# A change to a kernel

A Trainium2 kernel in raw Bass. Each change is traced through the code before it is run; then its result is given, and at the end why.

## The inputs

From the reference program:

~~~python
kernel_name = 'mk_adaln_d1_jaxref_r8_5775f3'
_drawn_inputs = setup_inputs
def setup_inputs(seed: int=0):
    np.random.seed(seed)
    _w = jnp.asarray
    def _L0_attn_setup():
        import jax, jax.numpy as jnp
        import numpy as np
        DT = 1.0
        N_HEAD = 16
        key = jax.random.key(seed)
        ks = jax.random.split(key, 10)
        B, T, D = (2, 256, 128)
        s = 1.0 / np.sqrt(D)
        return {'x': jax.random.normal(ks[0], (B, T, D), dtype=jnp.float32), 'Wq': jax.random.uniform(ks[1], (D, D), jnp.float32, -s, s), 'bq': jnp.zeros((D,), jnp.float32), 'Wk': jax.random.uniform(ks[2], (D, D), jnp.float32, -s, s), 'bk': jnp.zeros((D,), jnp.float32), 'Wv': jax.random.uniform(ks[3], (D, D), jnp.float32, -s, s), 'bv': jnp.zeros((D,), jnp.float32), 'Wo': jax.random.uniform(ks[4], (D, D), jnp.float32, -s, s), 'bo': jnp.zeros((D,), jnp.float32), 'alpha': jnp.float32(0.01)}
    _L0_attn_in = _L0_attn_setup()
    def _L0_ffn_setup():
        import jax, jax.numpy as jnp
        import numpy as np
        B, S, D = (2, 256, 128)
        E, K, F = (16, 2, 64)
        FS = 128
        key = jax.random.key(seed)
        ks = jax.random.split(key, 8)
        def w(k, shape, fan_in):
            return jax.random.normal(k, shape, jnp.float32) / np.sqrt(fan_in).astype(np.float32)
        return {'x': jax.random.normal(ks[0], (B, S, D), jnp.float32), 'Wr': w(ks[1], (D, E), D), 'Wg': w(ks[2], (E, D, F), D), 'Wu': w(ks[3], (E, D, F), D), 'Wd': w(ks[4], (E, F, D), F), 'Sg': w(ks[5], (D, FS), D), 'Su': w(ks[6], (D, FS), D), 'Sd': w(ks[7], (FS, D), FS)}
    _L0_ffn_in = _L0_ffn_setup()
    _L0_c = _w((lambda *s: np.random.randn(*s).astype(np.float32) * 0.05)(8, 128))
    _L0_wmod = _w((lambda *s: np.random.randn(*s).astype(np.float32) * 0.05)(128, 6 * 128) * 128 ** (-0.5))
    _d = {'L0_attn_x': _L0_attn_in['x'], 'L0_attn_Wq': _L0_attn_in['Wq'], 'L0_attn_bq': _L0_attn_in['bq'], 'L0_attn_Wk': _L0_attn_in['Wk'], 'L0_attn_bk': _L0_attn_in['bk'], 'L0_attn_Wv': _L0_attn_in['Wv'], 'L0_attn_bv': _L0_attn_in['bv'], 'L0_attn_Wo': _L0_attn_in['Wo'], 'L0_attn_bo': _L0_attn_in['bo'], 'L0_attn_alpha': _L0_attn_in['alpha'], 'L0_ffn_Wr': _L0_ffn_in['Wr'], 'L0_ffn_Wg': _L0_ffn_in['Wg'], 'L0_ffn_Wu': _L0_ffn_in['Wu'], 'L0_ffn_Wd': _L0_ffn_in['Wd'], 'L0_ffn_Sg': _L0_ffn_in['Sg'], 'L0_ffn_Su': _L0_ffn_in['Su'], 'L0_ffn_Sd': _L0_ffn_in['Sd'], 'L0_c': _L0_c, 'L0_wmod': _L0_wmod}
    _x0 = _d['L0_attn_x']
    _d['L0_attn_x'] = jax.random.normal(jax.random.fold_in(jax.random.key(seed), 1), (8, 256, 128), dtype=_x0.dtype)
    del _x0
    return _d
def setup_inputs(seed=0):
    import zlib
    import numpy as np
    out = dict(_drawn_inputs(seed))
    spreads = {'L0_attn_bq': (0.0, 0.8),
     'L0_attn_bk': (0.0, 0.8),
     'L0_attn_bv': (0.0, 0.564),
     'L0_attn_bo': (0.0, 0.313)}
    factors = {'L0_attn_Wq': 8.0,
     'L0_attn_Wk': 8.0,
     'L0_attn_Wv': 8.0,
     'L0_attn_Wo': 3.802,
     'L0_ffn_Wr': 3.323,
     'L0_ffn_Wg': 3.324,
     'L0_ffn_Wu': 3.144,
     'L0_ffn_Wd': 3.139}
    for name, (base, spread) in spreads.items():
        noise = np.random.default_rng([zlib.crc32(name.encode()), seed]).standard_normal(out[name].shape)
        drawn = base * np.exp(spread * noise) if base else spread * noise
        out[name] = jnp.asarray(drawn.astype(out[name].dtype))
    for name, factor in factors.items():
        out[name] = (out[name] * factor).astype(out[name].dtype)
    return out
~~~

## The kernel

This version passes the check below. Parts that the changes do not touch are left out, as marked.

~~~python
from contextlib import ExitStack
import numpy as np
import concourse.bass as bass
from concourse import mybir
F32 = mybir.dt.float32
F32R = mybir.dt.float32r
BF16 = mybir.dt.bfloat16
ALU = mybir.AluOpType
ACT = mybir.ActivationFunctionType
AX_X = mybir.AxisListType.X
P = 128
NB, SEQ, D = 8, 256, 128
HEADS, HD = 16, 8
E, FE, FS = 16, 64, 128
EPS = 1e-5
CHUNK = 512
NCHUNK = NB * SEQ // CHUNK
TT = CHUNK // P
BPC = CHUNK // SEQ
QUAD = 4
NG = HEADS // QUAD
STEPS = BPC * HEADS
QUADS = STEPS // QUAD
SLOTS = 4
VW, VD = 32, 9
NU = E * FE // P + FS // P
# ... lines 27 to 29 left out
RING = 2 * QUAD
SB = QUAD
FR = 5
GU = 4
LAG_D = 5
NEG = -3.0e38
# ... lines 36 to 42 stand in the diff
GA_IN, SB_IN, CB_IN, GB_IN = range(2, 6)
def build(nc, x, c_t, w_first, v_first, w_attn, vecs, alpha, w_r, w_gu, w_d, w_mod, lag, ident, out):
    x_v = x.rearrange("(n p) d -> p n d", p=P)
    out_v = out.rearrange("(n p) d -> p n d", p=P)
    cw_dram = nc.dram_tensor("cw_dram", [NCHUNK, E, CHUNK], F32)
    with ExitStack() as ctx:
# ... lines 49 to 52 left out
        id_f = sb("id_f", [P, P])
        decay = sb("decay", [P, BPC, SEQ])
        alpha_sb, nalpha = sb("alpha_sb", [P, 1]), sb("nalpha", [P, 1])
        wa_sb = sb("wa_sb", [P, 4, D])
        vec_sb = sb("vec_sb", [P, 4])
        wf_sb, vf_sb = sb("wf_sb", [P, 2, P]), sb("vf_sb", [P, 2, 3])
        wr_sb = sb("wr_sb", [P, E])
        wgu_sb = sb("wgu_sb", [P, NU, 2, P])
        wgu_hi = sb("wgu_hi", [P, NU, 2, P], F32R)
        wgu_lo = sb("wgu_lo", [P, NU, 2, P], F32R)
        wd_sb = sb("wd_sb", [P, NU, D])
        wd_hi = sb("wd_hi", [P, NU, D], F32R)
        wd_lo = sb("wd_lo", [P, NU, D], F32R)
        wmod_sb = sb("wmod_sb", [P, 6, D])
        ct_sb, silu_c = sb("ct_sb", [P, NB]), sb("silu_c", [P, NB])
        mod_t = sb("mod_t", [P, 6, NB])
        gate_s, gate_m = sb("gate_s", [P, 2, NB]), sb("gate_m", [P, 2, NB])
        bo2, ga_bo = sb("bo2", [P, 1]), sb("ga_bo", [P, NB])
        nhalf, spare = sb("nhalf", [P, TT]), sb("spare", [P, TT])
        x_all = sb("x_all", [P, NCHUNK * TT, D])
        stats, mv, var_e, rstd = (sb("stats", [P, TT, 6]), sb("mv", [P, TT, 2]),
                                  sb("var_e", [P, TT]), sb("rstd", [P, TT]))
        stats2, mv2, var_e2, rstd2 = (sb("stats2", [P, TT, 6]), sb("mv2", [P, TT, 2]),
                                      sb("var_e2", [P, TT]), sb("rstd2", [P, TT]))
        xn, xn2 = sb("xn", [P, TT, D]), sb("xn2", [P, TT, D])
        nmean, nmr = sb("nmean", [P, TT]), sb("nmr", [P, TT])
        nmean2, nmr2 = sb("nmean2", [P, TT]), sb("nmr2", [P, TT])
        h_t, h2_t = sb("h_t", [P, CHUNK]), sb("h2_t", [P, CHUNK])
# ... lines 81 to 83 left out
        qk_st = sb("qk_st", [P, 2, NG, CHUNK], F32R)
        v_one = sb("v_one", [P, 2, TT * HEADS * VW + 16])
# ... lines 86 to 93 left out
        attn_t, res_t = sb("attn_t", [P, CHUNK]), sb("res_t", [P, CHUNK])
# ... lines 95 to 98 left out
        cw = sb("cw", [P, TT, E])
        cw_t = sb("cw_t", [E, CHUNK])
        cwb = sb("cwb", [P, ROUTED, CHUNK])
        act_hi = sb("act_hi", [P, FR, CHUNK], F32R)
        act_lo = sb("act_lo", [P, FR, CHUNK], F32R)
# ... lines 104 to 114 stand in the diff
            "h2t_ok h2hi_ok h2lo_ok r_done lg_ok top_ok fill_ok ls_ok struck_ok ex_ok zs_ok rz_ok em_ok "
            "cw_ok cwt_done cwt_ok cw_out "
            "gate_done up_done silu_done mul_done act_ok ahi_ok alo_ok down_done yt_ok yx_done "
            "y_added alo_last").split()}
        s_st = [sem(f"stacked{g}") for g in range(NG)]
# ... lines 120 to 126 left out
        def stack_slot(eng, g, slot):
            bq, bk = SLOT_BLOCKS[slot]
            eng.dma_start(qk_st[slot:P:SLOTS, :, g, :].bitcast(F32),
                          qk[32 * g:32 * g + 32, bq:bk + 1:bk - bq, :].bitcast(F32)).then_inc(s_st[g], 16)
        def turn_bank(i, n):
            if i * STEPS + n < NCHUNK * STEPS - PAIR:
                return ps_t[n % PAIR]
            return ps_s[PAIR + n % PAIR]
        def tiles_of(ap):
            return ap[:].rearrange("p (t k) -> p t k", t=TT)
        def seq_cols(b):
# ... lines 138 to 162 stand in the diff
                sp.dma_start(cw_dram[c], cw_t[:]).then_inc(s["cw_out"], 16)
            def weights_in(c, u):
                if c:
                    sp.wait_ge(s["mul_done"], (c - 1) * ROUTED + u + 1)
                for k in range(2):
                    e = 2 * u + k
                    sp.dma_start(cwb[k * FE:k * FE + FE, u, :],
                                 cw_dram[c, e:e + 1, :].to_broadcast([FE, CHUNK])).then_inc(s_cwb[u], 16)
            for c in range(NCHUNK):
# ... lines 172 to 177 stand in the diff
                weights_in(0, u)
            weights_out(1)
            for c in range(NCHUNK):
                for u in range(ROUTED):
                    if c + 1 < NCHUNK:
                        if u == 0:
                            sp.wait_ge(s["cw_out"], 16 * (c + 2))
                        weights_in(c + 1, u)
                    if u == LAG_D + 2 and c:
                        sp.wait_ge(s["y_added"], c)
                        sp.dma_start(out_v[:, (c - 1) * TT:c * TT, :], xs_of(c - 1)).then_inc(s_out, 16)
# ... lines 189 to 191 left out
            for b in range(BPC):
                rows = slice(c * TT + BPC * b, c * TT + BPC * b + BPC)
                sp.wait_ge(s["y_added"], NCHUNK + b)
# ... lines 195 to 197 left out
        def _(pool):
# ... lines 199 to 208 left out
            def shift_of(c, nmean_, rstd_, nmr_, ready, mid, done):
                pool.wait_ge(s[ready], c + 1)
                pool.wait_ge(s[mid], c + 1)
                nc.gpsimd.tensor_tensor(nmr_[:], nmean_[:], rstd_[:], ALU.mult).then_inc(s[done], 1)
            def ln1(c):
                rstd_of(c, mv, var_e, rstd, nmean, "mv_ok", "vare_ok", "rstd_ok", "nmean_ok", "nmr_ok")
                shift_of(c, nmean, rstd, nmr, "rstd_ok", "nmean_ok", "nmr_ok")
# ... lines 216 to 222 left out
            def negdiff(i, q):
                for n in range(QUAD * q, QUAD * q + QUAD):
                    pool.wait_ge(s["ttr_done"], i * STEPS + n + 1)
                    for t in range(BPC):
                        last = nc.gpsimd.tensor_scalar(sc[:, n % RING, t, :], sc[:, n % RING, t, :], -1.0,
                                                       mx[:, n % RING, t:t + 1], ALU.mult, ALU.add)
                    last.then_inc(s["nd_done"], 1)
# ... lines 230 to 246 stand in the diff
                for u in range(NU if i < NCHUNK - 1 else NU - 1):
                    pool.wait_ge(s["ahi_ok"], i * NU + u + 1)
                    nc.gpsimd.tensor_tensor(act_lo[:, (i * NU + u) % FR, :], act[:, (i * NU + u) % FR, :],
                                            act_hi[:, (i * NU + u) % FR, :].bitcast(F32), ALU.subtract).then_inc(s["alo_ok"], 1)
                    if i == 0 and u == 6:
# ... lines 252 to 255 left out
        def _(act_e):
            def affine(dst, src, at, scale, bias):
                return nc.scalar.activation(dst, src, ACT.Identity, bias=bias[:, at:at + 1],
                                            scale=scale[:, at:at + 1])
            def h1(c):
                act_e.wait_ge(s["lnt_done"], c + 1)
                for b in range(BPC):
                    last = affine(h_t[:, seq_cols(b)], ps_m[:, seq_cols(b)], c * BPC + b,
                                  mod_t[:, CA1, :], mod_t[:, SA, :])
                last.then_inc(s["h_ok"], 1)
            def xn_of(c, rstd_, nmr_, dst, ready, done, tiles=range(TT)):
                act_e.wait_ge(s[ready], c + 1)
                for t in tiles:
                    last = nc.scalar.activation(dst[:, t, :], x_all[:, c * TT + t, :], ACT.Identity,
                                                bias=nmr_[:, t:t + 1], scale=rstd_[:, t:t + 1])
                if tiles[-1] == TT - 1:
                    last.then_inc(s[done], 1)
            def qk_hi_of(c, i, ps):
                act_e.wait_ge(s["qk_mm"], c * 2 + i + 1)
                if c and i == 0:
                    act_e.wait_ge(s_st[NG - 1], c * STACK)
                nc.scalar.activation(qk[:, (Q_HI, K_HI)[i], :], ps[:], ACT.Identity,
                                     bias=vec_sb[:, (B_Q, B_K)[i]:(B_Q, B_K)[i] + 1],
                                     scale=1.0).then_inc(s["qk_hi_ok"], 1)
            def v_take(c, ps):
                act_e.wait_ge(s["v_mm"], c + 1)
                if c > 1:
                    act_e.wait_ge(s["pv_done"], (c - 1) * QUADS)
                cells = v_one[:, c % 2, 0:TT * HEADS * VW].rearrange("p (a w) -> p a w", w=VW)
                nc.scalar.activation(cells[:, :, VD:VD + HD], ps[:].rearrange("p (a d) -> p a d", d=HD),
                                     ACT.Copy).then_inc(s["v_ok"], 1)
            def out_t(c, k):
                act_e.wait_ge(s["pv_done"], c * QUADS + 4 * k + 4)
                if 2 * c + k >= 2:
                    act_e.wait_ge(s["c_done"], 2 * c + k - 1)
                nc.scalar.activation(o_t[:, k, :], ps_o[:], ACT.Copy).then_inc(s["ot_ok"], 1)
            def exps(i, q, half):
                for n in range(QUAD * q + PAIR * half, QUAD * q + PAIR * half + PAIR):
                    act_e.wait_ge(s["t_done"], i * STEPS + n + 1)
                    if n % QUAD == 0 and (i or n >= RING):
                        act_e.wait_ge(s["pv_done"], i * QUADS + n // QUAD - 1)
                    nc.scalar.activation(pr[:, n % RING, :, :].rearrange("p a b -> p (a b)"), turn_bank(i, n)[:],
                                         ACT.Exp, scale=-1.0).then_inc(s["exp_done"], 1)
            def attn_take(c):
                act_e.wait_ge(s["at_done"], c + 1)
# ... lines 301 to 306 stand in the diff
            def h2(c):
                act_e.wait_ge(s["ln2t_done"], c + 1)
                if c:
                    act_e.wait_ge(s["h2lo_ok"], c)
                for b in range(BPC):
                    last = affine(h2_t[:, seq_cols(b)], ps_m[:, seq_cols(b)], c * BPC + b,
                                  mod_t[:, CB1, :], mod_t[:, SB_, :])
                last.then_inc(s["h2t_ok"], 1)
            def h2_upper(c):
                act_e.wait_ge(s["h2t_ok"], c + 1)
                nc.scalar.activation(of_chunk(h2_hi, c), h2_t[:], ACT.Copy).then_inc(s["h2hi_ok"], 1)
            def r_take(c):
                act_e.wait_ge(s["r_done"], c + 1)
                if c:
                    act_e.wait_ge(s["struck_ok"], c)
# ... lines 322 to 331 left out
            def split(k):
                if k == 0:
                    act_e.wait_ge(s["ld_ffn"], 48)
                nc.scalar.activation(wgu_hi[:, k, :, :], wgu_sb[:, k, :, :], ACT.Copy)
                nc.scalar.activation(wd_hi[:, k, :], wd_sb[:, k, :], ACT.Copy).then_inc(s["whi_ok"], 1)
# ... lines 337 to 342 left out
            def late(i, q):
                prev, nxt = i > 0, i < NCHUNK - 1
                if q == 0 and i > 1:
                    h2(i - 2)
                if q == 1 and prev:
                    out_t(i - 1, 1)
                if q == 1 and i > 1:
                    r_take(i - 2)
                if q == 2 and nxt:
                    h1(i + 1)
                if q == 3 and nxt:
                    qk_hi_of(i + 1, 0, ps_m)
                if q == 2 and not nxt:
                    attn_take(i - 1)
                if q == 6 and not nxt:
                    h2(i - 1)
                if q == 4 and prev and nxt:
                    gated(i - 1)
                if q == 5:
                    out_t(i, 0)
                if q == 6 and nxt:
                    v_take(i + 1, ps_m)
                if q == (7 if nxt else 5) and i > 1:
                    weights_take(i - 2)
            def chunk(i):
                prev, nxt = i > 0, i < NCHUNK - 1
                for q in range(QUADS):
# ... lines 370 to 382 left out
                        h2_upper(i - 1)
                    if q == (7 if nxt else 5) and prev:
                        xn_of(i - 1, rstd2, nmr2, xn2, "nmr2_ok", "xn2_ok")
                    if q == 1 and nxt:
# ... lines 387 to 413 stand in the diff
            r_take(NCHUNK - 2)
            exps(NCHUNK - 1, QUADS - 1, 1)
            router_exp(NCHUNK - 2)
            def upper(i, u):
                act_e.wait_ge(s["act_ok"], i * NU + u + 1)
                if i * NU + u >= FR:
                    act_e.wait_ge(s["down_done"], i * NU + u + 1 - FR)
                nc.scalar.activation(act_hi[:, (i * NU + u) % FR, :], act[:, (i * NU + u) % FR, :], ACT.Copy).then_inc(s["ahi_ok"], 1)
            def affine_y(c, b):
                at = c * BPC + b
                return nc.scalar.activation(y_t[:, seq_cols(b)], ps_y[c % 2][:, seq_cols(b)], ACT.Identity,
                                            scale=mod_t[:, GB, at:at + 1])
            def y_gated(c):
                act_e.wait_ge(s["down_done"], c * NU + NU)
# ... lines 428 to 431 left out
            for i in range(NCHUNK):
                for u in range(NU):
                    act_e.wait_ge(s["gate_done"], i * NU + u + 1)
                    n = i * NU + u
                    gate = ps_gu[2 * n % GU]
# ... lines 437 to 472 left out
            act_e.wait_ge(s["down_done"], NCHUNK * NU)
# ... lines 474 to 476 left out
        def _(dve):
            def ln_stats(c, st, sem_st):
                for t in range(TT):
                    last = nc.vector.bn_stats(st[:, t, :], x_all[:, c * TT + t, :])
                last.then_inc(s[sem_st], 1)
            def ln_mean(c, st, mv_, sem_st, sem_mv):
                dve.wait_ge(s[sem_st], c + 1)
# ... lines 484 to 495 stand in the diff
                nc.vector.scalar_tensor_tensor(qk[:, (Q_LO, K_LO)[i], :], ps[:], bias,
                                               qk[:, (Q_HI, K_HI)[i], :].bitcast(F32), ALU.add,
                                               ALU.subtract).then_inc(s["qk_lo_ok"], 1)
            def norm(c, k):
                heads = ps_m[:].rearrange("p (a w) -> p a w", w=VW)[:, :, 0:2 * VD].rearrange(
                    "p a (l w) -> p a l w", l=2)
                dve.wait_ge(s["c_done"], 2 * c + k + 1)
                nc.vector.reciprocal(rsum[:], heads[:, :, :, HD]).then_inc(s["rs_ok"], 1)
# ... lines 504 to 506 left out
                nc.vector.tensor_tensor(attn[:, :, 2 * k:2 * k + 2, :], heads[:, :, :, 0:HD],
                                        rsum[:].unsqueeze(3).to_broadcast([P, TT * QUAD, 2, HD]),
                                        ALU.mult).then_inc(s["norm_ok"], 1)
# ... lines 510 to 550 left out
            def head(i, n):
                dve.wait_ge(s["s_done"], i * STEPS + n + 1)
                if i or n >= RING:
                    dve.wait_ge(s["t_done"], i * STEPS + n - RING + 1)
                for t in range(BPC):
                    last = nc.vector.tensor_tensor_reduce(
                        sc[:, n % RING, t, :], ps_s[n % SB][:, t * SEQ:t * SEQ + SEQ], decay[:, t, :],
                        1.0, NEG, ALU.mult, ALU.max, mx[:, n % RING, t:t + 1])
                last.then_inc(s["ttr_done"], 1)
# ... lines 560 to 570 left out
            def split(k):
                dve.wait_ge(s["whi_ok"], k + 1)
                nc.vector.tensor_tensor(wgu_lo[:, k, :, :], wgu_sb[:, k, :, :],
                                        wgu_hi[:, k, :, :].bitcast(F32), ALU.subtract)
                nc.vector.tensor_tensor(wd_lo[:, k, :], wd_sb[:, k, :], wd_hi[:, k, :].bitcast(F32),
                                        ALU.subtract).then_inc(s["wlo_ok"], 1)
# ... lines 577 to 585 left out
            def late(i, q):
                prev, nxt = i > 0, i < NCHUNK - 1
                if q == 0 and nxt:
                    if not prev:
                        dve.wait_ge(s["ld_x"], 16)
                    ln_stats(i + 1, stats, "stats_ok")
                    ln_mean(i + 1, stats, mv, "stats_ok", "mv_ok")
                if q == 5 and nxt:
                    qk_lo_of(i + 1, 1, ps_m)
                if q == (6 if nxt else 4) and prev:
                    ln_stats(i - 1, stats2, "stats2_ok")
                    ln_mean(i - 1, stats2, mv2, "stats2_ok", "mv2_ok")
                if q == 7 and not nxt:
                    h2_lo_of(i - 1)
                    route_a(i - 1)
                    route_b(i - 1)
                if i > 1:
                    if q == 1:
                        h2_lo_of(i - 2)
                    if q == 2:
                        route_a(i - 2)
                        route_b(i - 2)
# ... lines 608 to 665 stand in the diff
                dve.wait_ge(s["yx_done"], c + 1)
                nc.vector.tensor_tensor(xs_of(c), xs_of(c), ps_x[:].rearrange("p (t d) -> p t d", t=TT),
                                        ALU.add).then_inc(s["y_added"], 1)
            c = NCHUNK - 1
            for i in range(NCHUNK):
                for u in range(NU):
                    n, r = i * NU + u, (i * NU + u) % FR
                    gate, up = ps_gu[2 * n % GU], ps_gu[(2 * n + 1) % GU]
                    dve.wait_ge(s["up_done"], n + 1)
                    if u < ROUTED:
                        dve.wait_ge(s_cwb[u], 32 * (i + 1))
                        nc.vector.tensor_tensor(gate_u[:, n % 2, :], up[:], cwb[:, u, :],
                                                ALU.mult).then_inc(s["mul_done"], 1)
# ... lines 679 to 715 left out
        def _(pe):
            def mm(o, l, r, start=True, stop=True, check=True, transpose=False):
                return nc.tensor.matmul(o, l, r, start=start, stop=stop, skip_group_check=not check,
                                        is_transpose=transpose or None)
# ... lines 720 to 725 left out
            def lnt(c):
                pe.wait_ge(s["xn_ok"], c + 1)
                transpose4(ps_m, xn).then_inc(s["lnt_done"], 1)
            def project(c, i, ps):
                pe.wait_ge(s["h_ok"], c + 1)
                mm(ps[:], wa_sb[:, (W_Q, W_K)[i], :], h_t[:]).then_inc(s["qk_mm"], 1)
            def project_v(c, ps):
                pe.wait_ge(s["h_ok"], c + 1)
                for t in range(TT):
                    last = mm(ps[:, t * P:t * P + P], h_t[:, t * P:t * P + P], wa_sb[:, W_V, :])
                last.then_inc(s["v_mm"], 1)
# ... lines 737 to 743 stand in the diff
                    pe.wait_ge(s["ttr_done"], i * STEPS + QUAD * q)
                for t in range(BPC):
                    for j in range(QUAD):
                        rows, q0 = slice(32 * j, 32 * j + 32), b * SEQ + t * P
                        last = mm(ps_s[j][:, t * SEQ:t * SEQ + SEQ], qk_st[rows, 0, g, q0:q0 + P],
                                  qk_st[rows, 1, g, b * SEQ:b * SEQ + SEQ])
                        if t == BPC - 1:
                            last.then_inc(s["s_done"], 1)
            def turn(i, q, half):
                for n in range(QUAD * q + PAIR * half, QUAD * q + PAIR * half + PAIR):
# ... lines 754 to 756 left out
                    for kt in range(BPC):
                        for qt in range(BPC):
                            at = kt * SEQ + qt * P
                            last = mm(turn_bank(i, n)[:, at:at + P], sc[:, n % RING, qt, kt * P:kt * P + P], id_f[:],
                                      transpose=True)
                    last.then_inc(s["t_done"], 1)
            def values(i, q):
                g, b = q // BPC, q % BPC
# ... lines 765 to 771 stand in the diff
                    for j in range(QUAD):
                        cell = (((b * BPC + kt) * NG + g) * QUAD + j) * VW + VD * (1 - g % 2)
                        last = mm(ps_o[VW * j:VW * j + VW, b * SEQ:b * SEQ + SEQ],
                                  v_one[:, i % 2, cell:cell + VW], pr[:, (QUAD * q + j) % RING, kt, :],
                                  start=q % 4 == 0 and kt == 0, stop=q % 4 == 3 and kt == BPC - 1, check=False)
                last.then_inc(s["pv_done"], 1)
            def by_token(c, k):
                pe.wait_ge(s["ot_ok"], 2 * c + k + 1)
                transpose4(ps_m, o_t[:, k, :].rearrange("p (t k) -> p t k", t=TT)).then_inc(s["c_done"], 1)
            def attn_turn(c):
                pe.wait_ge(s["norm_ok"], 2 * c + 2)
                transpose4(ps_m, attn[:].rearrange("p (t j) g d -> p t (j g d)", t=TT)).then_inc(s["at_done"], 1)
            def project_o(c):
                pe.wait_ge(s["at_ok"], c + 1)
                mm(ps_m[:], wa_sb[:, W_O, :], attn_t[:]).then_inc(s["wo_done"], 1)
# ... lines 787 to 832 left out
            def late(i, q):
# ... lines 834 to 865 left out
                if q == 4 and i and nxt:
                    pe.wait_ge(s["qk_lo_ok"], 2 * i + 3)
                    project_o(i - 1)
                if q == 6 and nxt:
                    if i:
                        pe.wait_ge(s["x2_ok"], i)
                    else:
                        pe.wait_ge(s["qk_lo_ok"], 4)
# ... lines 874 to 876 left out
                    weights_turn(i - 2)
            def chunk(i):
                for q in range(QUADS):
                    if i or q:
                        scores(i, q)
# ... lines 882 to 922 stand in the diff
            values(NCHUNK - 1, QUADS - 2)
            turn(NCHUNK - 1, QUADS - 1, 1)
            pe.wait_ge(s["wlo_ok"], NU)
            def part(i, u, half, done):
# ... lines 927 to 929 left out
                mm(dst[:], wgu_hi[:, u, half, :], lo, start=False).then_inc(s[done], 1)
# ... lines 931 to 997 left out
def kernel(**inputs):
# ... lines 999 to 1005 left out
    w_gu = np.stack([by_unit(a["Wg"], a["Sg"]), by_unit(a["Wu"], a["Su"])], axis=2)
    w_d = np.concatenate([a["Wd"].reshape(E // 2, P, D), a["Sd"].reshape(1, P, D)]).transpose(1, 0, 2)
# ... lines 1008 to 1010 left out
    feature, slot = rows // 32 * HD + rows % 32 // SLOTS, rows % SLOTS
    w_first = np.stack([a["Wq"][feature].T, a["Wk"][feature].T], axis=1)
    low = np.array(SLOT_BLOCKS)[slot]
    masks = [(low[:, 0] == Q_LO).astype(np.float32), (low[:, 1] == K_LO).astype(np.float32)]
    v_first = np.stack([np.stack([a[b][feature], m, np.where(m, a[b][feature], 0).astype(np.float32)], axis=1)
                        for b, m in (("bq", masks[0]), ("bk", masks[1]))], axis=1)
    w_attn = np.stack([a["Wq"].T, a["Wk"].T, a["Wv"].T, by_slot(a["Wo"].T)], axis=1)
    vecs = np.stack([a["bq"], a["bk"], by_slot(a["bv"]), a["bo"]], axis=1)
    tok = np.arange(SEQ)
    lag = np.abs(tok[:, None] - tok[None, :]).astype(np.float32).reshape(BPC, P, SEQ).transpose(1, 0, 2)
    ident = np.eye(P, dtype=np.float32)
# ... lines 1022 to 1035 left out
~~~

## The check

Each version is built for the chip and then run in the instruction-level simulator with its race detector on. The run must end, and the outputs must be finite and agree with the reference within bounds. A version can fail by a data race, a semaphore race, a deadlock, NaN or inf, wrong values, a read of memory that it has not written, or a refusal by the build. The simulator fills memory that was never written with NaN and refuses most reads of bytes that still belong to an earlier tile.

## Change 1, to the kernel above

~~~diff
--- before.py
+++ after.py
@@ -36,7 +36,7 @@
 HUGE = 3.0e38
 Q_HI, Q_LO, K_LO, K_HI = range(4)
 SLOT_BLOCKS = ((Q_HI, K_HI), (Q_HI, K_LO), (Q_LO, K_HI), (Q_LO, K_LO))
-SPLITS = ((), (0,), (1,), (2, 3), (4,), (5, 6), (7, 8), ())
+SPLITS = ((0, 2), (0, 3), (0, 4), (0, 5), (0, 6), (1, 2), (1, 3), (1, 4), (2, 3))
 W_Q, W_K, W_V, W_O = range(4)
 B_Q, B_K, B_V, B_O = range(4)
 SA, CA1, SB_, CB1, GA, GB = range(6)
@@ -104,11 +104,12 @@
         y_t = res_t
         bank = [ctx.enter_context(nc.psum_tensor(f"bank{i}", [P, CHUNK], F32)) for i in range(8)]
         ps_s, ps_t, ps_o, ps_m = bank[0:SB], bank[SB:SB + 2], bank[6], bank[7]
+        ps_first = (*ps_t, ps_m, ps_o)
         ps_gu, ps_y, ps_x = bank[0:GU], bank[GU:GU + 2], bank[6]
         ps_turned = (ps_x, ps_m)
         s = {n: sem(n) for n in (
-            "ld_x0 ld_x ld_mod ld_mod_b ld_first ld_attn ld_decay ld_ffn nalpha_ok decay_raw decay_ok silu_ok modt_mm modt_ok modb_mm modb_ok "
-            "first_mm first_hi first_ok bo_mm bo_ok gate_a gate_b gate_c gate_ok gabo_ok vone_ok pool_init lg_init whi_ok wlo_ok "
+            "ld_x0 ld_x0b ld_ct ld_x ld_mod ld_mod_b ld_first ld_attn ld_decay ld_ffn nalpha_ok decay_raw decay_ok silu_ok modt_mm modt_ok modb_mm modb_ok "
+            "stats_a mv_a vare_a rstd_a xn_a lnt_a h_a warm_ok first_mm first_hi first_ok bo_mm bo_ok gate_a gate_b gate_c gate_ok gabo_ok vone_ok pool_init lg_init whi_ok wlo_ok "
             "stats_ok mv_ok vare_ok rstd_ok nmean_ok nmr_ok xn_ok lnt_done h_ok qk_mm qk_hi_ok qk_lo_ok v_mm v_ok "
             "s_done ttr_done nd_done t_done exp_done pv_done ot_ok c_done rs_ok norm_ok "
             "at_done at_ok wo_done rt_ok rx_done x2_ok stats2_ok mv2_ok vare2_ok rstd2_ok nmean2_ok nmr2_ok xn2_ok ln2t_done "
@@ -138,25 +139,33 @@
             return slice(b * SEQ, b * SEQ + SEQ)
         @block.sync
         def _(sp):
-            sp.dma_start(x_all[:, 0:TT, :], x_v[:, 0:TT, :]).then_inc(s["ld_x0"], 16)
-            for ap, dram in ((ct_sb[:], c_t), (wmod_sb[:, SA:CA1 + 1, :], w_mod[:, SA:CA1 + 1, :])):
-                sp.dma_start(ap, dram).then_inc(s["ld_mod"], 16)
-            sp.dma_start(wmod_sb[:, GA_IN:, :], w_mod[:, GA_IN:, :]).then_inc(s["ld_mod_b"], 16)
-            for ap, dram in ((id_f[:], ident), (wf_sb[:], w_first), (vf_sb[:], v_first)):
-                sp.dma_start(ap, dram).then_inc(s["ld_first"], 16)
-            for ap, dram in ((wa_sb[:], w_attn), (vec_sb[:], vecs)):
-                sp.dma_start(ap, dram).then_inc(s["ld_attn"], 16)
-            for ap, dram in ((decay[:], lag), (alpha_sb[:], alpha.to_broadcast([P, 1]))):
-                sp.dma_start(ap, dram).then_inc(s["ld_decay"], 16)
-            sp.dma_start(x_all[:, TT:, :], x_v[:, TT:, :]).then_inc(s["ld_x"], 16)
-            for ap, dram in ((wr_sb[:], w_r), (wgu_sb[:], w_gu), (wd_sb[:], w_d)):
-                sp.dma_start(ap, dram).then_inc(s["ld_ffn"], 16)
+            def load(ap, dram, done):
+                sp.dma_start(ap, dram).then_inc(s[done], 16)
+            load(x_all[:, 0:BPC, :], x_v[:, 0:BPC, :], "ld_x0")
+            load(ct_sb[:], c_t, "ld_ct")
+            load(wmod_sb[:, SA:CA1 + 1, :], w_mod[:, SA:CA1 + 1, :], "ld_mod")
+            load(id_f[:], ident, "ld_first")
+            load(x_all[:, BPC:TT, :], x_v[:, BPC:TT, :], "ld_x0b")
+            load(wf_sb[:], w_first, "ld_first")
+            load(alpha_sb[:], alpha.to_broadcast([P, 1]), "ld_decay")
+            load(decay[:], lag, "ld_decay")
+            load(vf_sb[:], v_first, "ld_first")
+            load(wmod_sb[:, GA_IN:, :], w_mod[:, GA_IN:, :], "ld_mod_b")
+            load(wa_sb[:], w_attn, "ld_attn")
+            load(vec_sb[:], vecs, "ld_attn")
+            load(x_all[:, TT:, :], x_v[:, TT:, :], "ld_x")
             def stack(c, g):
-                if g == (0 if c else 1):
-                    sp.wait_ge(s["qk_lo_ok"], c * 2 + 2)
                 if c:
+                    if g == 0:
+                        sp.wait_ge(s["qk_lo_ok"], c * 2 + 2)
                     sp.wait_ge(s["s_done"], (c - 1) * STEPS + 8 * g + 8)
-                for slot in range(SLOTS):
+                    for slot in range(SLOTS):
+                        stack_slot(sp, g, slot)
+                    return
+                for slot, (done, count) in ((0, ("qk_hi_ok", 2)), (2, ("qk_lo_ok", 1)),
+                                            (1, ("qk_lo_ok", 2)), (3, ("qk_lo_ok", 2))):
+                    if g == 1:
+                        sp.wait_ge(s[done], count)
                     stack_slot(sp, g, slot)
             def weights_out(c):
                 sp.wait_ge(s["cwt_ok"], c + 1)
@@ -172,6 +181,9 @@
                 for g in range(NG):
                     if c or g:
                         stack(c, g)
+                if c == 0:
+                    for ap, dram in ((wr_sb[:], w_r), (wgu_sb[:], w_gu), (wd_sb[:], w_d)):
+                        load(ap, dram, "ld_ffn")
             weights_out(0)
             sp.wait_ge(s["cw_out"], 16)
             for u in range(ROUTED):
@@ -230,17 +242,28 @@
             def chunk(i):
                 for q in range(QUADS):
                     negdiff(i, q)
-                    if q == 0 and i < NCHUNK - 1:
+                    if q == (0 if i else 1) and i < NCHUNK - 1:
                         ln1(i + 1)
+                    if i == 0 and q == 0:
+                        clear_v(1)
                     if q == (4 if i == NCHUNK - 1 else 6) and i:
                         ln2(i - 1)
-            pool.wait_ge(s["pool_init"], 1)
-            nc.gpsimd.memset(v_one[:], 0.0).then_inc(s["pool_init"], 1)
-            pool.wait_ge(s["pool_init"], 2)
-            for k in range(2):
+            def root_first(tiles_, ready, mid, done):
+                pool.wait_ge(s[ready], 1)
+                nc.gpsimd.tensor_scalar(var_e[:, tiles_], mv[:, tiles_, 1], 1.0, EPS, ALU.mult, ALU.add).then_inc(s[mid], 1)
+                pool.wait_ge(s[mid], 1)
+                nc.gpsimd.tensor_tensor(rstd[:, tiles_], var_e[:, tiles_], nhalf[:, tiles_], ALU.pow).then_inc(s[done], 1)
+            def clear_v(k):
+                nc.gpsimd.memset(v_one[:, k, :], 0.0).then_inc(s["pool_init"], 1)
+                pool.wait_ge(s["pool_init"], k + 2)
                 cells = v_one[:, k, 0:TT * HEADS * VW].rearrange("p (a w) -> p a w", w=VW)
                 nc.gpsimd.memset(cells[:, :, VD + HD:VD + HD + 1], 1.0).then_inc(s["vone_ok"], 1)
-            ln1(0)
+            pool.wait_ge(s["pool_init"], 1)
+            root_first(slice(0, BPC), "mv_a", "vare_a", "rstd_a")
+            root_first(slice(BPC, TT), "mv_ok", "vare_ok", "rstd_ok")
+            nc.gpsimd.tensor_scalar(nmean[:], mv[:, :, 0], -1.0, None, ALU.mult).then_inc(s["nmean_ok"], 1)
+            shift_of(0, nmean, rstd, nmr, "rstd_ok", "nmean_ok", "nmr_ok")
+            clear_v(0)
             for i in range(NCHUNK):
                 chunk(i)
             for i in range(NCHUNK):
@@ -301,6 +324,8 @@
                 nc.scalar.activation(attn_t[:], ps_m[:], ACT.Copy).then_inc(s["at_ok"], 1)
             def gated(c):
                 act_e.wait_ge(s["wo_done"], c + 1)
+                if c == 0:
+                    act_e.wait_ge(s["gabo_ok"], 1)
                 for b in range(BPC):
                     last = affine(res_t[:, seq_cols(b)], ps_m[:, seq_cols(b)], c * BPC + b, mod_t[:, GA, :], ga_bo)
                 last.then_inc(s["rt_ok"], 1)
@@ -387,27 +412,33 @@
                         xn_of(i + 1, rstd, nmr, xn, "nmr_ok", "xn_ok")
                     if q == 3 and i > 1:
                         router_exp(i - 2)
-                    if not prev:
-                        for k in SPLITS[q]:
-                            split(k)
-            act_e.wait_ge(s["ld_mod"], 32)
+                    if (i, q) in SPLITS:
+                        split(SPLITS.index((i, q)))
+            act_e.wait_ge(s["ld_ct"], 16)
             nc.scalar.activation(silu_c[:], ct_sb[:], ACT.Silu).then_inc(s["silu_ok"], 1)
             act_e.wait_ge(s["pool_init"], 1)
             nc.scalar.activation(spare[:], nhalf[:], ACT.Exp)
+            def h_first(b, ready, done):
+                act_e.wait_ge(s[ready], 1)
+                affine(h_t[:, seq_cols(b)], ps_first[2 + b][:, 0:SEQ], b, mod_t[:, CA1, :],
+                       mod_t[:, SA, :]).then_inc(s[done], 1)
+            def first_hi(b):
+                for k in range(2):
+                    act_e.wait_ge(s["first_mm"], 2 * b + k + 1)
+                    nc.scalar.activation(act_hi[:, k, seq_cols(b)], ps_first[2 * b + k][:, 0:SEQ], ACT.Identity,
+                                         bias=vf_sb[:, k, 2:3], scale=vf_sb[:, k, 1:2]).then_inc(s["first_hi"], 1)
             act_e.wait_ge(s["modt_ok"], 2)
-            h1(0)
+            h_first(0, "lnt_a", "h_a")
             act_e.wait_ge(s["ld_decay"], 32)
             act_e.wait_ge(s["nalpha_ok"], 1)
             nc.scalar.activation(decay[:], decay[:], ACT.Exp, scale=nalpha[:, 0:1]).then_inc(s["decay_raw"], 1)
-            for k in range(2):
-                act_e.wait_ge(s["first_mm"], k + 1)
-                nc.scalar.activation(act_hi[:, k, :], ps_t[k][:], ACT.Identity, bias=vf_sb[:, k, 2:3],
-                                     scale=vf_sb[:, k, 1:2]).then_inc(s["first_hi"], 1)
-            qk_hi_of(0, 0, ps_m)
-            qk_hi_of(0, 1, ps_o)
-            act_e.wait_ge(s["vone_ok"], 2)
-            v_take(0, ps_t[0])
-            act_e.wait_ge(s["gabo_ok"], 1)
+            first_hi(0)
+            h_first(1, "lnt_done", "h_ok")
+            first_hi(1)
+            qk_hi_of(0, 0, ps_t[0])
+            qk_hi_of(0, 1, ps_t[1])
+            act_e.wait_ge(s["vone_ok"], 1)
+            v_take(0, ps_m)
             for i in range(NCHUNK):
                 chunk(i)
             exps(NCHUNK - 1, QUADS - 1, 0)
@@ -484,12 +515,6 @@
                 for t in range(TT):
                     last = nc.vector.bn_aggr(mv_[:, t, :], st[:, t, :])
                 last.then_inc(s[sem_mv], 1)
-            def ln_apply0():
-                dve.wait_ge(s["rstd_ok"], 1)
-                for t in range(TT):
-                    last = nc.vector.tensor_scalar(xn[:, t, :], x_all[:, t, :], mv[:, t, 0:1], rstd[:, t:t + 1],
-                                                   ALU.subtract, ALU.mult)
-                last.then_inc(s["xn_ok"], 1)
             def qk_lo_of(c, i, ps):
                 dve.wait_ge(s["qk_hi_ok"], c * 2 + i + 1)
                 bias = vec_sb[:, (B_Q, B_K)[i]:(B_Q, B_K)[i] + 1]
@@ -608,58 +633,83 @@
                     if q == 4:
                         route_c(i - 2)
             def chunk(i):
-                for q in range(1 if i == 0 else 0, QUADS):
+                for q in range(3 if i == 0 else 0, QUADS):
                     head(i, QUAD * q)
                     early(i, q)
                     for n in range(QUAD * q + 1, QUAD * q + QUAD):
                         head(i, n)
                     late(i, q)
-                    if i == 0:
-                        for k in SPLITS[q - 1]:
-                            split(k)
-            dve.wait_ge(s["ld_x0"], 16)
-            ln_stats(0, stats, "stats_ok")
-            ln_mean(0, stats, mv, "stats_ok", "mv_ok")
+                    if (i, q - 1) in SPLITS:
+                        split(SPLITS.index((i, q - 1)))
+            nc.vector.memset(attn_t[:], 0.0).then_inc(s["warm_ok"], 1)
+            def stats_first(tiles_, loaded, st_done, done):
+                dve.wait_ge(s[loaded], 16)
+                for t in tiles_:
+                    last = nc.vector.bn_stats(stats[:, t, :], x_all[:, t, :])
+                last.then_inc(s[st_done], 1)
+                dve.wait_ge(s[st_done], 1)
+                for t in tiles_:
+                    last = nc.vector.bn_aggr(mv[:, t, :], stats[:, t, :])
+                last.then_inc(s[done], 1)
+            def xn_first(tiles_, ready, done):
+                dve.wait_ge(s[ready], 1)
+                for t in tiles_:
+                    last = nc.vector.tensor_scalar(xn[:, t, :], x_all[:, t, :], mv[:, t, 0:1], rstd[:, t:t + 1],
+                                                   ALU.subtract, ALU.mult)
+                last.then_inc(s[done], 1)
+            def first_lo(b, k):
+                dve.wait_ge(s["first_hi"], 2 * b + k + 1)
+                nc.vector.scalar_tensor_tensor(qk_st[:, k, 0, seq_cols(b)], ps_first[2 * b + k][:, 0:SEQ], vf_sb[:, k, 0:1],
+                                               act_hi[:, k, seq_cols(b)].bitcast(F32), ALU.add,
+                                               ALU.subtract).then_inc(s["first_ok"], 1)
+            stats_first(range(0, BPC), "ld_x0", "stats_a", "mv_a")
+            stats_first(range(BPC, TT), "ld_x0b", "stats_ok", "mv_ok")
+            xn_first(range(0, BPC), "rstd_a", "xn_a")
             dve.wait_ge(s["modt_mm"], 1)
             nc.vector.tensor_copy(mod_t[:, SA, :], ps_s[0][:, 0:NB]).then_inc(s["modt_ok"], 1)
             nc.vector.tensor_scalar(mod_t[:, CA1, :], ps_s[0][:, NB:2 * NB], 1.0, None, ALU.add).then_inc(s["modt_ok"], 1)
-            ln_apply0()
+            xn_first(range(BPC, TT), "rstd_ok", "xn_ok")
             dve.wait_ge(s["ld_decay"], 32)
             nc.vector.tensor_scalar(nalpha[:], alpha_sb[:], -1.0, None, ALU.mult).then_inc(s["nalpha_ok"], 1)
+            first_lo(0, 0)
+            first_lo(0, 1)
+            dve.wait_ge(s["decay_raw"], 1)
+            nc.vector.tensor_scalar(decay[:], decay[:], float(HD) ** -0.5, None, ALU.mult).then_inc(s["decay_ok"], 1)
             dve.wait_ge(s["modb_mm"], 1)
-            nc.vector.tensor_copy(mod_t[:, SB_, :], ps_s[1][:, 0:NB]).then_inc(s["modb_ok"], 1)
-            nc.vector.tensor_scalar(mod_t[:, CB1, :], ps_s[1][:, NB:2 * NB], 1.0, None, ALU.add).then_inc(s["modb_ok"], 1)
+            nc.vector.tensor_copy(mod_t[:, SB_, :], ps_m[:, 0:NB]).then_inc(s["modb_ok"], 1)
+            nc.vector.tensor_scalar(mod_t[:, CB1, :], ps_m[:, NB:2 * NB], 1.0, None, ALU.add).then_inc(s["modb_ok"], 1)
             gate = mod_t[:, GA:GB + 1, :]
-            nc.vector.tensor_copy(gate, ps_s[1][:, 2 * NB:4 * NB].rearrange("p (m b) -> p m b", m=2)).then_inc(s["gate_a"], 1)
+            nc.vector.tensor_copy(gate, ps_m[:, 2 * NB:4 * NB].rearrange("p (m b) -> p m b", m=2)).then_inc(s["gate_a"], 1)
+            dve.wait_ge(s["lg_init"], 1)
+            dve.wait_ge(s["decay_ok"], 1)
+            head(0, 0)
+            head(0, 1)
+            first_lo(1, 0)
+            first_lo(1, 1)
+            head(0, 2)
+            qk_lo_of(0, 0, ps_t[0])
+            head(0, 3)
+            qk_lo_of(0, 1, ps_t[1])
+            dve.wait_ge(s["bo_mm"], 1)
+            nc.vector.tensor_tensor(bo2[:], ps_o[:, 0:1], vec_sb[:, B_O:B_O + 1], ALU.add).then_inc(s["bo_ok"], 1)
+            head(0, 4)
+            head(0, 5)
+            late(0, 0)
+            head(0, 6)
+            head(0, 7)
             dve.wait_ge(s["gate_a"], 1)
             nc.vector.tensor_scalar(gate_s[:], gate, 0.0, 2.0, ALU.is_ge, ALU.mult).then_inc(s["gate_b"], 1)
             dve.wait_ge(s["gate_b"], 1)
             nc.vector.tensor_scalar(gate_s[:], gate_s[:], -1.0, None, ALU.add).then_inc(s["gate_b"], 1)
             dve.wait_ge(s["gate_b"], 2)
             nc.vector.tensor_tensor(gate_m[:], gate, gate_s[:], ALU.mult).then_inc(s["gate_c"], 1)
+            for n in range(2 * QUAD, 3 * QUAD):
+                head(0, n)
             dve.wait_ge(s["gate_c"], 1)
             nc.vector.scalar_tensor_tensor(gate, gate_m[:], 0.25, gate_s[:], ALU.max, ALU.mult).then_inc(s["gate_ok"], 1)
-            for k in range(2):
-                dve.wait_ge(s["first_hi"], k + 1)
-                nc.vector.scalar_tensor_tensor(qk_st[:, k, 0, :], ps_t[k][:], vf_sb[:, k, 0:1],
-                                               act_hi[:, k, :].bitcast(F32), ALU.add,
-                                               ALU.subtract).then_inc(s["first_ok"], 1)
-            dve.wait_ge(s["bo_mm"], 1)
-            nc.vector.tensor_tensor(bo2[:], ps_s[2][:, 0:1], vec_sb[:, B_O:B_O + 1], ALU.add).then_inc(s["bo_ok"], 1)
-            dve.wait_ge(s["decay_raw"], 1)
-            nc.vector.tensor_scalar(decay[:], decay[:], float(HD) ** -0.5, None, ALU.mult).then_inc(s["decay_ok"], 1)
-            dve.wait_ge(s["lg_init"], 1)
-            dve.wait_ge(s["decay_ok"], 1)
-            head(0, 0)
-            qk_lo_of(0, 0, ps_m)
-            head(0, 1)
-            qk_lo_of(0, 1, ps_o)
-            for n in range(2, QUAD):
-                head(0, n)
             dve.wait_ge(s["bo_ok"], 1)
             dve.wait_ge(s["gate_ok"], 1)
             nc.vector.tensor_scalar(ga_bo[:], mod_t[:, GA, :], bo2[:, 0:1], None, ALU.mult).then_inc(s["gabo_ok"], 1)
-            late(0, 0)
             for i in range(NCHUNK):
                 chunk(i)
             def y_add(c):
@@ -737,7 +787,7 @@
             def scores(i, q):
                 g, b = q // BPC, q % BPC
                 if i == 0 and g == 0:
-                    pe.wait_ge(s["first_ok"], 2)
+                    pe.wait_ge(s["first_ok"], 2 * b + 2)
                 elif b == 0:
                     pe.wait_ge(s_st[g], (i if g == 0 else i + 1) * STACK)
                 if i or q:
@@ -765,7 +815,7 @@
                 pe.wait_ge(s["exp_done"], i * STEPS + QUAD * q + QUAD)
                 if q == 0:
                     pe.wait_ge(s["v_ok"], i + 1)
-                    pe.wait_ge(s["qk_lo_ok"], 2)
+                    pe.wait_ge(s["bo_ok"], 1)
                 if q % 4 == 0 and (i or q):
                     pe.wait_ge(s["ot_ok"], 2 * i + q // 4)
                 for kt in range(BPC):
@@ -882,41 +932,60 @@
                     early(i, q)
                     if q:
                         if i == 0 and q == 1:
-                            pe.wait_ge(s["v_ok"], 1)
+                            pe.wait_ge(s["qk_lo_ok"], 2)
                         turn(i, q - 1, 0)
                     elif i:
                         turn(i - 1, QUADS - 1, 0)
+                    if q > 1:
+                        values(i, q - 2)
+                    elif i:
+                        values(i - 1, QUADS - 2 + q)
                     late(i, q)
                     if q:
                         turn(i, q - 1, 1)
                     elif i:
                         turn(i - 1, QUADS - 1, 1)
-                    if q > 1:
-                        values(i, q - 2)
-                    elif i:
-                        values(i - 1, QUADS - 2 + q)
-            pe.wait_ge(s["ld_mod"], 32)
+                    if i == 0 and q == 1:
+                        pe.wait_ge(s["bo_ok"], 1)
+                        for k in range(2):
+                            mm(ps_o[:], attn_t[:, 0:P], attn_t[:])
+            pe.wait_ge(s["warm_ok"], 1)
+            for k in range(6):
+                mm(ps_o[:, 0:P], attn_t[:, 0:P], attn_t[:, 0:P])
+            pe.wait_ge(s["ld_mod"], 16)
             pe.wait_ge(s["silu_ok"], 1)
             for k, m in enumerate((SA, CA1)):
                 last = mm(ps_s[0][:, k * NB:k * NB + NB], wmod_sb[:, m, :], silu_c[:])
             last.then_inc(s["modt_mm"], 1)
+            def lnt_first(b, ready, done):
+                pe.wait_ge(s[ready], 1)
+                for t in range(BPC * b, BPC * b + BPC):
+                    last = mm(ps_first[2 + b][:, t % BPC * P:t % BPC * P + P], xn[:, t, :], id_f[:], transpose=True)
+                last.then_inc(s[done], 1)
+            def first(b, k):
+                mm(ps_first[2 * b + k][:, 0:SEQ], wf_sb[:, k, :], h_t[:, seq_cols(b)]).then_inc(s["first_mm"], 1)
+            pe.wait_ge(s["ld_first"], 48)
+            lnt_first(0, "xn_a", "lnt_a")
+            pe.wait_ge(s["h_a"], 1)
+            first(0, 0)
+            first(0, 1)
+            lnt_first(1, "xn_ok", "lnt_done")
             pe.wait_ge(s["ld_mod_b"], 16)
             for k, m in enumerate((SB_IN, CB_IN, GA_IN, GB_IN)):
-                last = mm(ps_s[1][:, k * NB:k * NB + NB], wmod_sb[:, m, :], silu_c[:])
+                last = mm(ps_m[:, k * NB:k * NB + NB], wmod_sb[:, m, :], silu_c[:])
             last.then_inc(s["modb_mm"], 1)
-            pe.wait_ge(s["ld_first"], 48)
-            lnt(0)
+            pe.wait_ge(s["modt_ok"], 2)
+            scores(0, 0)
             pe.wait_ge(s["h_ok"], 1)
-            for k in range(2):
-                mm(ps_t[k][:], wf_sb[:, k, :], h_t[:]).then_inc(s["first_mm"], 1)
+            pe.wait_ge(s["gate_a"], 1)
+            first(1, 0)
+            first(1, 1)
             pe.wait_ge(s["ld_attn"], 32)
-            mm(ps_s[2][:, 0:1], wa_sb[:, W_O, :], vec_sb[:, B_V:B_V + 1]).then_inc(s["bo_mm"], 1)
-            project(0, 0, ps_m)
-            project(0, 1, ps_o)
-            pe.wait_ge(s["gate_a"], 1)
-            pe.wait_ge(s["bo_ok"], 1)
-            scores(0, 0)
-            project_v(0, ps_t[0])
+            project(0, 0, ps_t[0])
+            project(0, 1, ps_t[1])
+            pe.wait_ge(s["first_ok"], 4)
+            mm(ps_o[:, 0:1], wa_sb[:, W_O, :], vec_sb[:, B_V:B_V + 1]).then_inc(s["bo_mm"], 1)
+            project_v(0, ps_m)
             for i in range(NCHUNK):
                 chunk(i)
             turn(NCHUNK - 1, QUADS - 1, 0)
~~~

### Trace

**Step 1. Hunks in order.**
- `SPLITS` becomes nine (chunk, quad) pairs.
- `ps_first` = banks 4, 5, 7, 6. New semaphores are `ld_x0b`, `ld_ct`, `stats_a`, `mv_a`, `vare_a`, `rstd_a`, `xn_a`, `lnt_a`, `h_a`, `warm_ok`.
- sync: loads are reordered, x chunk 0 is halved, `stack(0, 1)` waits per slot, and the FFN loads follow `stack(0, g)`.
- Pool: `root_first` runs on halves, `nmean` is written by hand, `clear_v` is split, and `ln1(1)` moves to q=1.
- ACT: `gabo_ok` moves into `gated(0)`, and `h_first` and `first_hi` run per half.
- DVE: `ln_apply0` goes. `stats_first`, `xn_first` and `first_lo` come, heads 0..11 are written by hand, and `chunk(0)` starts at q=3.
- PE: `first_ok` becomes 2b+2, `values` waits `bo_ok`, `values` precedes `late`, warm matmuls use bank 6, and the prologue is reordered.

**Step 2. Loads.** `ld_first` has three increments and a wait for 48. `ld_decay` and `ld_attn` have two each and waits for 32. Single loads are waited at 16. The Trainium skill's DMA page says only the full count means all data landed, and every wait here is for a full count. `vf_sb` is read after `first_mm`, which follows PE's `ld_first` 48.

**Step 3. Stacking.** Slot 0 (Q_HI, K_HI) waits `qk_hi_ok` 2. Slot 2 (Q_LO, K_HI) adds `qk_lo_ok` 1. Slots 1 and 3 need K_LO and wait 2. Groups 2 and 3 follow on the same issuer. Each pair is written before its copy.

**Step 4. Splits.** There are nine pairs and NU = 9. ACT split 0 at (0,2) waits `ld_ffn` 48. DVE performs it at q=3, the first trip of its new `chunk(0)`. The last pair, (2,3), comes well before PE's `wlo_ok` 9. The count closes.

**Step 5. Banks 7 and 6.** `lnt_first(0)` writes bank 7, ACT reads it and raises `h_a`, and PE waits `h_a`. The modulation matmuls then write bank 7, and DVE's third read raises `gate_a`. PE waits `gate_a` before `first(1, 0)` writes bank 7. Bank 6 takes warm writes, then `lnt_first(1)`. ACT's `h_first(1)` raises `h_ok`, and PE waits it before `first(1, 1)`. `pe.wait_ge(s["first_ok"], 4)` precedes both `bo_mm` into bank 6 and `project_v` into bank 7.

**Step 6. Banks 4, 5 and 0.** `project(0, 0, ps_t[0])` overwrites bank 4 after `scores(0, 0)` waited `first_ok` 2, so both `first_lo(0, k)` reads are over. `turn(0, 0, 0)` writes them after `qk_lo_ok` 2. `scores(0, 0)` reuses bank 0 after `modt_ok` 2. Does `lnt(1)` hit bank 7 before `v_take(0)` has read it? It waits `xn_ok` 2, raised by ACT after `v_take(0)` in its strict FIFO.

**Step 7. Warm matmuls.** `attn_t` is zeroed before `warm_ok`, so the operands are finite. The pair at q=1 waits `bo_ok`, which protects `bo2`'s read of bank 6. `values(0, 0)` starts each quadrant with `start=True`, which clears the bank's bits there. Neither value nor NaN leaks.

**Step 8. Prologue cycle?** `first_ok` 2 comes from ACT `first_hi(0)`, after `nalpha_ok`, which DVE issues earlier. `s_done` 1 and 2 release heads 0 and 1, and then `first_lo(1, k)` needs `first_mm` 3 and 4, held by `h_ok` and `gate_a`, both already raised. `first_ok` 4 releases `bo_mm`. Head 4 needs `scores(0, 1)`, released by `ttr_done` 4. No cycle appears. Moving `values` before `late` meets hidden late lines on PE. The printed `out_t(i, 0)` at q=5 needs `values(i, 3)`, which PE issues at its q=5, so that one is served.

**Step 9. `v_one`.** `clear_v(0)` takes `pool_init` to 2 and `vone_ok` to 1, then ACT's `v_take(0)` runs. `clear_v(1)` runs after `negdiff(0, 0)` and before `ln1(1)`. The chain `nmr_ok` 2, `xn_ok`, projection, `v_take(1)` comes after it, on different cells from the ones column.

**Step 10. `mv`.** Pool order is now: pow raises `rstd_ok`, then `nc.gpsimd.tensor_scalar(nmean[:], mv[:, :, 0], -1.0, None, ALU.mult)` reads all four tiles of `mv`, then `nmr`, `clear_v(0)`, `negdiff(0, 0)`. DVE `late(0, 0)` calls `ln_mean(1, stats, mv, ...)`, whose `bn_aggr` overwrites the same `mv`. Its only waits are `ld_x` 16 and `stats_ok` 2. Is the read ordered before this write?

**Step 11. DVE waits before that write.** They are `rstd_ok` 1, which pow raises before the `nmean` instruction and which therefore does not cover it, then `ld_decay`, `first_hi`, `decay_raw`, `modb_mm`, `lg_init`, `decay_ok`, `s_done` up to 6, `qk_hi_ok` 2 and `bo_mm`. Heads 4 and 5 have n < RING = 8, so they skip `t_done`. The line raising `lg_init` is left out.

**Step 12. Indirect chains.** After the `nmean` read, Pool raises `nmean_ok`, `nmr_ok`, `pool_init` 2, `vone_ok` and `nd_done`. ACT waits `vone_ok` only after both `qk_hi_of` calls, so `qk_hi_ok` 2 carries nothing. PE needs `nd_done` first in `turn(0, 0, 0)`, which follows `scores(0, 1)`, the source of `s_done` 5 and 6. `bo_mm` depends on `first_ok` 4 alone. PE's hidden `early(0, 0)` and `late(0, 0)` could only help with a wait not printed. No printed chain orders the two accesses.

**Step 13. Other trips.** For i ≥ 1, heads wait `t_done`, hence `nd_done`, hence Pool past its `mv` reads, so the write is ordered. The gap belongs to chunk 0. The former prologue used the partly hidden `rstd_of`; whether it read `mv` for the mean before its pow cannot be seen. The new code plainly puts that read after.

**Step 14. Weighing.** Banks, counts and the start-up cycle close. What remains is a write-after-read on `mv` between Pool's hand-written `nmean` and DVE's `late(0, 0)`. In time the read probably lands far earlier, so values would likely be right, but a race detector that follows semaphores should report it. The hidden PE, `rstd_of` and `lg_init` lines leave some doubt. The forecast is a data race on `mv`.

Verdict before the run: it fails with a data race (chance of passing: 40 in 100).

### Result

The version failed with a data race.

~~~text
RaceCondition: Single-core race (core 0)
WRITE(mv) without proper synchronization with prior op READ(mv) which is Pool instruction #12, but this WRITE is only synchronized with Pool instructions through #11.
Prior Instruction I-271 :  PL TensorScalarPtr out=[dt.float32@nmean_set:[[4, 128], [1, 4]]] in=[dt.float32@mv_set:[[8, 128], [2, 4]], -1] op0=AluOpType.mult reverse0=False op1=AluOpType.bypass reverse1=False apply_transpose=False is_tensor_scalar_addr=False is_scalar_tensor_tensor=False is_tensor_tensor_scan=False negate_second_output=False  update:S[nmean_ok]++1
Current Instruction I-1558 : DVE BNStatsAggregate wait:S[stats_ok]>=2 out=[dt.float32@mv_set:[[8, 128], [1, 2]]] in=[dt.float32@stats_set:[[24, 128], [1, 6]]] 
~~~

## Trying a fix

Step 10 found this fault. Pool instruction #12 is its `nmean` read of `mv`, which raises `nmean_ok`; the racing `BNStatsAggregate`, waiting `stats_ok` 2, belongs to DVE `late(0, 0)`. The repair must make DVE wait for `nmean_ok` 1 before that write.

~~~diff
--- before.py
+++ after.py
@@ -614,4 +614,5 @@
                     if not prev:
                         dve.wait_ge(s["ld_x"], 16)
+                        dve.wait_ge(s["nmean_ok"], 1)
                     ln_stats(i + 1, stats, "stats_ok")
                     ln_mean(i + 1, stats, mv, "stats_ok", "mv_ok")
~~~

The new wait covers Pool's read of all of `mv` before DVE overwrites it for chunk 1. Pool raises `nmean_ok` without waiting for any later DVE work, so no start-up cycle forms. The second increment follows the counted one on Pool, so the count is safe. The remaining risk is a second fault hidden so far, chiefly in moving `values` before PE's partly printed `late`; the printed order suggests that it holds. Chance of passing: 72 in 100.

The patched version passed the check.

The run confirms that the added wait ends the race and that no second fault shows; the patched version was not run on a chip. `nmean_ok` is raised by the read itself, so the patch cures the fault. The finding spans steps 10 to 12, as step 10 alone leaves the question open. "The second increment follows" is likely, since it rests on the left-out `rstd_of`. "Must" was too strict: a wait for `nmr_ok` 1, which Pool raises after `nmean_ok` 1, would order the pair as well. Given up is `ln_stats` overlapping that read; `ln_mean` could wait instead.

## Why change 1 failed

The deciding rule is the Trainium skill's, on its architecture page: engines synchronize only through semaphores, and unsynced access to one memory is a real hazard. The old prologue called `ln1(0)`, whose `rstd_of` body is left out; likely it took the mean before raising `rstd_ok`.

Whether the chip would ever overlap the two accesses is unsettled: the read follows the pow at once, and DVE has many instructions before the write.

The trace in hindsight. The forecast was right, and by the right cause. Steps 10 to 12 decided it.

Three steps hold a false statement. Step 12: "`bo_mm` depends on `first_ok` 4 alone". PE also waits `ld_attn` 32 before the two projections that precede that matmul. Neither wait leads to Pool's read, so the finding stands.

Step 11's list is incomplete. DVE also waits `ld_x0`, `stats_a`, `ld_x0b`, `stats_ok` 1, `rstd_a` and `modt_mm` before the write. None of these follows Pool's read: Pool raises only `rstd_a` among them, and raises it earlier.

Step 8 says that `h_ok` is "already raised" once `s_done` 1 and 2 are. No wait ensures that. ACT raises it after `lnt_done`, whose matmuls PE issues before `scores(0, 0)`, so there is still no cycle.

Steps 11, 12 and 13 rested on left-out lines (`lg_init`, PE's late, early and turn waits, `rstd_of`). The message settles that none of them orders this pair in the failing version. It leaves open what `rstd_of` did. Step 8 left open whether moving `values` before the partly printed `late` closes a cycle; the patched version ran to its end, so it does not. Step 14's view that the read lands far earlier in time is a guess that no run shows.

To carry over. When a helper's work is written out by hand or reordered, check for each reused buffer that the semaphore its next writer waits for is raised by the last read on the other engine, by a later compute instruction there, or behind a wait or an explicit drain that covers that read, and not by an instruction just before that read. Check the first trip apart, since ring waits such as the one on `t_done` are skipped there.
